# A change to a kernel

A Trainium2 kernel in raw Bass. Each change is traced through the code before it is run; then its result is given, and at the end why.

## The inputs

From the reference program:

~~~python
kernel_name = 'mk_gnn_preln_d4_gnn_r32_1f10a5'
~~~

The reference program's inputs, by name, type and shape:

~~~text
x: float32 [3125, 32]
src: int32 [53125]
dst: int32 [53125]
edge_attr_16: float32 [53125, 16]
edge_type_20: int32 [53125]
L0_gnn_V1: float32 [8, 32, 32]
L0_gnn_a1: float32 [20, 8]
L0_gnn_loop1: float32 [32, 32]
L0_gnn_b1: float32 [32]
L0_gnn_V2: float32 [8, 32, 32]
L0_gnn_a2: float32 [20, 8]
L0_gnn_loop2: float32 [32, 32]
L0_gnn_b2: float32 [32]
L2_gnn_W1f: float32 [80, 64]
L2_gnn_b1f: float32 [64]
L2_gnn_W2f: float32 [64, 32]
L2_gnn_b2f: float32 [32]
L2_gnn_W1b: float32 [80, 64]
L2_gnn_b1b: float32 [64]
L2_gnn_W2b: float32 [64, 32]
L2_gnn_b2b: float32 [32]
L2_gnn_W1n: float32 [64, 64]
L2_gnn_b1n: float32 [64]
L2_gnn_W2n: float32 [64, 32]
L2_gnn_b2n: float32 [32]
L3_gnn_Wq: float32 [32, 32]
L3_gnn_Wk: float32 [32, 32]
L3_gnn_Wv: float32 [32, 32]
L3_gnn_Wo: float32 [32, 32]
~~~

## The kernel

This version passes the check below. Parts that the changes do not touch are left out, as marked.

~~~python
from contextlib import ExitStack
import concourse.bass as bass
from concourse import mybir
ALU = mybir.AluOpType
ACT = mybir.ActivationFunctionType
F32 = mybir.dt.float32
BF16 = mybir.dt.bfloat16
F16 = mybir.dt.float16
I32 = mybir.dt.int32
U32 = mybir.dt.uint32
AX_X = mybir.AxisListType.X
P = 128
N = 3125
E = 53125
R = 20
NBASIS = 8
F = 32
# ... lines 18 to 21 left out
NB = (N + P - 1) // P
NP_ = NB * P
# ... lines 24 to 29 left out
BUFS = 5
# ... lines 31 to 65 left out
def build(nc, a, out):
    ctx = ExitStack()
    def sb(stack, name, shape, dt=F32):
        return stack.enter_context(nc.sbuf_tensor(name, shape, dt))
# ... lines 70 to 86 left out
    with ctx:
        d = {
            "sorted": nc.dram_tensor("sorted_edges", ((T + 1) * P, REC), F32, kind="Internal").ap(),
            "messages": nc.dram_tensor("message_table", (NP_ * R, F), F32, kind="Internal").ap(),
            "nodes": nc.dram_tensor("node_table", (NP_, F), F32, kind="Internal").ap(),
            "type_rows": nc.dram_tensor("type_rows", (T, P), F16, kind="Internal").ap(),
            "src_rows": nc.dram_tensor("source_rows", (T, P), F16, kind="Internal").ap(),
            "kv": nc.dram_tensor("kv_table", (NP_, 2 * F), F32, kind="Internal").ap(),
        }
        s = {
# ... lines 97 to 100 left out
            "ones": sb(ctx, "ones", [P, P]),
# ... lines 102 to 108 left out
            "dcol": sb(ctx, "dst_columns", [1, 2, T], I32),
# ... lines 110 to 112 left out
            "node": sb(ctx, "node_numbers", [P, NB]),
            "lane": sb(ctx, "lane_number", [P, 1]),
        }
        s["moved"] = {name: [ctx.enter_context(nc.semaphore(f"{name}_moved{b}")) for b in range(max(BUFS, RBUFS))]
# ... lines 117 to 134 left out
def sort_edges(nc, a, s, d, sb, ps, sem):
    with ExitStack() as st:
# ... lines 137 to 144 left out
        with ExitStack() as st2:
# ... lines 146 to 175 left out
            with nc.Block() as block:
# ... lines 177 to 199 left out
                def _(pool):
                    pool.memset(s["ident"][:], 0.0).then_inc(consts, 1)
                    pool.memset(s["identb"][:], 0.0).then_inc(consts, 1)
                    pool.memset(s["ones"][:], 1.0).then_inc(consts, 1)
# ... lines 204 to 228 left out
                def _(dve):
# ... lines 230 to 288 left out
                    dve.tensor_scalar(s["dcol"][:, 0, :], dblk, float(F), None, ALU.mult)
                    dve.tensor_scalar(s["dcol"][:, 1, :], dblk, 1.0, None, ALU.mult)
                @block.tensor
                def _(pe):
                    pe.wait_ge(consts, 11)
                    pe.wait_ge(counts_ready, 1)
                    pe.matmul(pcnt[:, 0:NB], s["ones"][0:EP, :], cnt[:], start=True, stop=True)
# ... lines 296 to 298 left out
                    pe.matmul(pcol[0:NB, 0:1], upto[0:1, :], s["ones"][0:1, 0:1], start=True, stop=True)\
                        .then_inc(cols, 1)
                    pe.wait_ge(tmap, 1)
                    pe.matmul(pdb[0:1, 0:T], s["ones"][0:NB, 0:1], past, start=True, stop=True)\
# ... lines 303 to 331 left out
def edge_indices(s, d, sb, sem, st):
    f = sb(st, "index_scratch", [P, T])
    back = [sem(st, f"records_back{c}") for c in range(PARTS)]
    vs, ready = (sem(st, f"index_{n}") for n in ("steps", "ready"))
# ... lines 336 to 384 left out
TURNS = (NB + 3) // 4
def relation_weights(a, sb, sem, st, layer):
    V = sb(st, f"basis{layer}", [F, NBASIS, F])
    coef = sb(st, f"coef{layer}", [F, R * NBASIS])
    W = sb(st, f"w_rel{layer}", [F, R, F])
    Wt = sb(st, f"w_rel_term{layer}", [F, R, F])
    w_in, wstep, w_ready = (sem(st, f"{n}{layer}") for n in ("w_in", "wsteps", "w_ready"))
    def load(sp):
        sp.dma_start(V[:], a[f"L0_gnn_V{layer}"].rearrange("b i o -> i b o")).then_inc(w_in, 16)
        sp.dma_start(coef[:], a[f"L0_gnn_a{layer}"].rearrange("(z r) b -> z (r b)", z=1)
                     .to_broadcast([F, R * NBASIS])).then_inc(w_in, 16)
    def make(eng):
        w = Steps(eng, wstep)
        eng.wait_ge(w_in, 32)
        c3 = coef[:].rearrange("p (r b) -> p r b", b=NBASIS)
        for b in range(NBASIS):
            target = W if b == 0 else Wt
            cb = c3[:, :, b].unsqueeze(2).to_broadcast([F, R, F])
            vb = V[:, b, :].unsqueeze(1).to_broadcast([F, R, F])
            w.done(eng.tensor_tensor(target[:], cb, vb, ALU.mult))
            if b:
                w.done(eng.tensor_tensor(W[:], W[:], Wt[:], ALU.add))
        eng.sem_inc(w_ready, 1)
    return W, load, make, w_ready
def table_stage(nc, a, s, d, sb, ps, sem, st, layer, W, w_ready):
    half = R * F // 2
    y = [sb(st, f"message_rows{layer}{i}", [P, R * F]) for i in range(2)]
    pt = [ps(st, f"p_turn{layer}{i}", [P, BANK]) for i in range(2)]
    py = [[ps(st, f"p_message{layer}{i}{j}", [P, BANK]) for j in range(2)] for i in range(2)]
    x_in, x_zeroed = (sem(st, f"{n}{layer}") for n in ("x_in", "x_zeroed"))
    h_ready, vs, ln_var, ln_std = (sem(st, f"{n}{layer}") for n in ("h_ready", "vsteps", "ln_var", "ln_std"))
    turned, taken, made = (sem(st, f"{n}{layer}") for n in ("turned", "taken", "messages_made"))
    got = [sem(st, f"message_copied{layer}{j}") for j in range(2)]
    out = [sem(st, f"message_out{layer}{i}") for i in range(2)]
    def sp_part(sp):
        if layer == 1:
            sp.wait_ge(x_zeroed, 1)
            nodes_in(sp, s["x"], a["x"], x_in)
        for b in range(NB):
            sp.wait_ge(got[0], b + 1)
            sp.wait_ge(got[1], b + 1)
            sp.dma_start(d["messages"].rearrange("(n r) f -> n (r f)", r=R)[b * P:(b + 1) * P, :],
                         y[b % 2][:]).then_inc(out[b % 2], 16)
        sp.wait_ge(out[0], 16 * ((NB + 1) // 2))
        sp.wait_ge(out[1], 16 * (NB // 2))
    def dve_part(dve, beside=lambda b: None):
        v = Steps(dve, vs)
        if layer == 1:
            dve.memset(s["x"][:], 0.0).then_inc(x_zeroed, 1)
            v.done(dve.memset(s["hT"][F:F + 1, :], 1.0))
            dve.wait_ge(x_in, 32)
            norm_vector(dve, s, v, ln_var, ln_std)
        dve.sem_inc(h_ready, 1)
        copy_transposed(dve, dve.tensor_copy, s, pt, turned, taken)
        for b in range(NB):
            dve.wait_ge(made, b + 1)
            if b >= 2:
                dve.wait_ge(out[b % 2], 16 * (b // 2))
            dve.tensor_copy(y[b % 2][:, 0:half], py[b % 2][0][:, 0:half]).then_inc(got[0], 1)
            beside(b)
    def act_part(act, beside=lambda b: None):
        if layer == 1:
            norm_scalar(act, s, ln_var, ln_std)
        for b in range(NB):
            act.wait_ge(made, b + 1)
            if b >= 2:
                act.wait_ge(out[b % 2], 16 * (b // 2))
            act.copy(y[b % 2][:, half:2 * half], py[b % 2][1][:, 0:half]).then_inc(got[1], 1)
            beside(b)
    def pe_part(pe):
        transpose_nodes(pe, s, pt, h_ready, turned, taken)
        pe.wait_ge(taken, TURNS)
        pe.wait_ge(w_ready, 1)
        w2 = W[:].rearrange("p r f -> p (r f)")
        for b in range(NB):
            if b >= 2:
                for j in range(2):
                    pe.wait_ge(got[j], b - 1)
            for j in range(2):
                last = pe.matmul(py[b % 2][j][:, 0:half], s["hT"][0:F, b * P:(b + 1) * P],
# ... lines 465 to 471 stand in the diff
RW = RPT * P
MIDDLE = NP_ // 2
CHUNKS = (T + P - 1) // P
FIFTHS = 5
def edge_rows(s, d, sb, sem, st, pt):
    srcf = sb(st, "source_centred", [P, T])
    typf = sb(st, "type_float", [P, T])
    turned = [sb(st, f"{n}_turned", [P, CHUNKS, P], F16) for n in ("src", "type")]
    ready, done, copied, out = (sem(st, f"edge_rows_{n}") for n in ("ready", "done", "copied", "out"))
    def dve_part(dve):
        dve.tensor_scalar(srcf[:], s["rec"][:, :, SRC], float(-MIDDLE), None, ALU.add).then_inc(ready, 1)
        dve.tensor_copy(typf[:], s["rec"][:, :, TYPE]).then_inc(ready, 1)
        for i in range(2):
            dve.wait_ge(done, i + 1)
            for c in range(CHUNKS):
                m = min(P, T - c * P)
                last = dve.tensor_copy(turned[i][0:m, c, :], pt[0:m, i * BANK + c * P:i * BANK + (c + 1) * P])
            last.then_inc(copied, 1)
    def pe_part(pe):
        for i, x in enumerate((srcf, typf)):
            pe.wait_ge(ready, i + 1)
            for c in range(CHUNKS):
                m = min(P, T - c * P)
                last = pe.transpose(pt[0:m, i * BANK + c * P:i * BANK + (c + 1) * P], x[:, c * P:c * P + m],
                                    s["ident"][:])
            last.then_inc(done, 1)
    def sp_part(sp):
        full = T // P
        for i, n in enumerate(("src_rows", "type_rows")):
            sp.wait_ge(copied, i + 1)
            sp.dma_start(d[n][0:full * P, :].rearrange("(c p) e -> p c e", p=P),
                         turned[i][:, 0:full, :]).then_inc(out, 16)
            sp.dma_start(d[n][full * P:T, :], turned[i][0:T - full * P, full, :]).then_inc(out, 16)
        sp.wait_ge(out, 64)
    return {"dve": dve_part, "pe": pe_part, "sp": sp_part}
def add_up_pass(nc, a, s, d, sb, ps, sem, k, init, finish):
    name = f"rel{k}"
    with ExitStack() as st:
        acc = ps(st, f"{name}_acc", [P, 2 * BANK])
        parts = init(st, acc)
        with ExitStack() as st1:
            rows = [sb(st1, f"{name}_rows{b}", [P, RGT, F]) for b in range(RBUFS)]
            hot = [sb(st1, f"{name}_onehot{b}", [P, RG, P]) for b in range(RBUFS)]
            srcs = [sb(st1, f"{name}_sources{b}", [P, RW], F16) for b in range(RBUFS)]
            typs = [sb(st1, f"{name}_types{b}", [R, RW], F16) for b in range(RBUFS)]
            which = [sb(st1, f"{name}_source_onehot{b}", [P, NB, RW], BF16) for b in range(2)]
            kinds = [sb(st1, f"{name}_type_onehot{b}", [R, RW]) for b in range(2)]
            gT = [sb(st1, f"{name}_picked{b}", [3 * F, RW], BF16) for b in range(2)]
            coef = [sb(st1, f"{name}_coef{b}", [P, RPT, NBASIS]) for b in range(2)]
            terms = sb(st1, f"{name}_terms", [P, RPT, F, NBASIS])
            msg = [sb(st1, f"{name}_messages{b}", [P, RPT, F]) for b in range(2)]
            V = sb(st1, f"{name}_basis_parts", [3 * F, 3, F * NBASIS])
            Vin = sb(st1, f"{name}_basis", [3 * F, NBASIS * F])
            ab = sb(st1, f"{name}_type_coef", [R, NBASIS])
            hs = sb(st1, f"{name}_h_parts", [P, NB, 3, F], BF16)
            pp = [ps(st1, f"p_{name}_picked{b}", [P, BANK]) for b in range(2)]
# ... lines 528 to 541 stand in the diff
                @block.gpsimd
                def _(pool):
                    if k == 1:
                        pool.iota(s["node"][:], pattern=[[P, NB]], base=-MIDDLE, channel_multiplier=1,
                                  allow_small_or_imprecise_dtypes=True).then_inc(parts_ready, 1)
                        pool.iota(s["lane"][:], pattern=[[1, 1]], base=0, channel_multiplier=1,
                                  allow_small_or_imprecise_dtypes=True).then_inc(parts_ready, 1)
                    for g in range(RGROUPS):
                        b = g % RBUFS
                        if k == 1:
                            index["pool"](pool, g)
                        if g >= RBUFS:
                            pool.wait_ge(rows_used, g - RBUFS + 1)
                        for t in range(RGT):
                            pool.indirect_dma_start(
                                out=rows[b][:, t, :], out_offset=None, in_=d["messages"],
                                in_offset=bass.IndirectOffsetOnAxis(
                                    ap=s["idx_msg"][:, g * RG + t:g * RG + t + 1], axis=0)).then_inc(gathered[b], 16)
                @block.sync
                def _(sp):
                    if k == 1:
                        index["sp"](sp)
                    for j in range(3):
                        sp.dma_start(Vin[j * F:(j + 1) * F, :].rearrange("i (b o) -> i b o", o=F),
                                     a[f"L0_gnn_V{k}"].rearrange("b i o -> i b o")).then_inc(basis_in, 16)
                    sp.dma_start(ab[:], a[f"L0_gnn_a{k}"]).then_inc(basis_in, 16)
                    if k == 1:
                        edges["sp"](sp)
                    parts["sp"](sp)
                    for g in range(RGROUPS):
# ... lines 572 to 577 stand in the diff
                            sp.dma_start(x[b][:], d[n].rearrange("(z t) e -> z (t e)", z=1)[:, at:at + RW]
                                         .to_broadcast([m, RW])).then_inc(edge_in[b], 16)
                @block.vector
                def _(dve):
                    v = Steps(dve, steps)
                    v.done(dve.tensor_copy(lanes[:], s["iota"][:]))
                    if k == 1:
                        index["dve"](dve)
                        edges["dve"](dve)
                    v.done(dve.tensor_tensor(s["xc"][:], s["h"][:], top(s["h"][:]), ALU.subtract))
                    v.done(dve.tensor_tensor(s["sq"][:], s["xc"][:], top(s["xc"][:]), ALU.subtract))
                    for j, n in enumerate(("h", "xc", "sq")):
                        last = dve.tensor_copy(hs[:, :, j, :], top(s[n][:]).rearrange("p (b f) -> p b f", f=F))
                    v.done(last)
                    dve.wait_ge(basis_in, 64)
                    v.done(dve.tensor_copy(V[:, 0, :].rearrange("p (o b) -> p o b", b=NBASIS),
                                           Vin[:].rearrange("p (b o) -> p o b", o=F)))
                    v.done(split_parts(dve, v, V[:]))
                    dve.sem_inc(parts_ready, 1)
                    if k == 1:
                        dve.wait_ge(parts_ready, 3)
                    def onehots(g, lo, hi):
                        b = g % RBUFS
                        if g >= RBUFS and lo == 0:
                            dve.wait_ge(used, g - RBUFS + 1)
                        last = dve.tensor_tensor(hot[b][:, lo:hi, :], lanes[:].unsqueeze(1).to_broadcast([P, hi - lo, P]),
                                                 s["dstl"][:, g * RG + lo:g * RG + hi].unsqueeze(2)
                                                 .to_broadcast([P, hi - lo, P]), ALU.is_equal)
                        if hi == RG:
                            last.then_inc(hot_ready, 1)
                    def sources(g, lo, hi):
                        b = g % RBUFS
                        if lo == 0:
                            dve.wait_ge(edge_in[b], 32 * (g // RBUFS) + 32)
                            if g >= 2:
                                dve.wait_ge(pick_done, g - 1)
# ... lines 614 to 620 stand in the diff
                        if g >= 2:
                            dve.wait_ge(coef_done, g - 1)
                        dve.tensor_scalar(kinds[g % 2][:], typs[g % RBUFS][:], s["lane"][0:R, 0:1], None, ALU.is_equal)\
                            .then_inc(kinds_ready, 1)
                    def weigh(g):
                        dve.wait_ge(z_done, g + 1)
                        dve.wait_ge(coef_taken, g + 1)
                        if g >= 1:
                            dve.wait_ge(msg_ready, g)
                        dve.tensor_tensor(terms[:], pz[:, 0:RPT * NBASIS * F]
                                          .rearrange("p (t f b) -> p t f b", b=NBASIS, f=F),
                                          coef[g % 2][:].unsqueeze(2).to_broadcast([P, RPT, F, NBASIS]), ALU.mult)\
                            .then_inc(z_taken, 1)
                    def messages(g):
                        dve.wait_ge(z_taken, g + 1)
                        if g >= 2:
                            dve.wait_ge(used, g - 1)
                        dve.tensor_reduce(msg[g % 2][:], terms[:], AX_X, ALU.add)\
# ... lines 639 to 669 stand in the diff
                        edges["pe"](pe)
                    parts["pe"](pe)
                    regs = [[pe.alloc_register(f"{name}_col{i}{t}") for t in range(RG)] for i in range(3)]
                    def add(g, t, rhs):
                        col = pe.snap(regs[g % 3][t], min_val=0, max_val=(NB - 1) * F)
                        return pe.matmul(acc[:, bass.ds(col, F)], hot[g % RBUFS][:, t, :], rhs,
                                         start=False, stop=True, skip_group_check=True)
# ... lines 677 to 682 stand in the diff
                            last = pe.matmul(pp[g % 2][0:3 * F, 0:RW], hs[:, c].rearrange("p k f -> p (k f)"),
                                             which[g % 2][:, c, :], start=(c == 0), stop=(c == NB - 1))
                        last.then_inc(pick_done, 1)
                    def gathered_messages(g):
                        b = g % RBUFS
                        pe.wait_ge(hot_ready, g + 1)
                        pe.wait_ge(gathered[b], 16 * RGT * (g // RBUFS) + 16 * RGT)
                        for t in range(RGT):
                            last = add(g, t, rows[b][:, t, :])
                        last.then_inc(rows_used, 1)
                    def coefficients(g):
                        pe.wait_ge(kinds_ready, g + 1)
                        if g >= 1:
                            pe.wait_ge(coef_taken, g)
                        for t in range(RPT):
                            last = pe.matmul(pc[:, t * NBASIS:(t + 1) * NBASIS], kinds[g % 2][:, t * P:(t + 1) * P],
                                             ab[:], start=True, stop=True)
                        last.then_inc(coef_done, 1)
                    def basis_products(g):
                        pe.wait_ge(pick_taken, g + 1)
                        if g >= 1:
                            pe.wait_ge(z_taken, g)
                        for t in range(RPT):
                            for j in range(3):
                                last = pe.matmul(pz[:, t * NBASIS * F:(t + 1) * NBASIS * F],
                                                 gT[g % 2][:, t * P:(t + 1) * P], top(V[:])[:, j, :],
                                                 start=(j == 0), stop=(j == 2))
                        last.then_inc(z_done, 1)
                    def picked_messages(g):
                        pe.wait_ge(msg_ready, g + 1)
                        for t in range(RPT):
                            last = add(g, RGT + t, msg[g % 2][:, t, :])
                        last.then_inc(used, 1)
                    for g in range(RGROUPS):
# ... lines 717 to 727 stand in the diff
        pe.matmul(bank, s["ones"][0:1, :], zeros[0:1, :], start=True, stop=True, skip_group_check=True)
def relational_layers(nc, a, s, d, sb, ps, sem):
    def layer(k, after, load=None, **more):
        with ExitStack() as st0:
            loop = sb(st0, f"w_loop{k}", [F + 1, F])
            loop_in = sem(st0, f"loop_in{k}")
            def init(st, acc):
                def sp_part(sp):
                    sp.dma_start(loop[0:F, :], a[f"L0_gnn_loop{k}"]).then_inc(loop_in, 16)
                    sp.dma_start(loop[F:F + 1, :], a[f"L0_gnn_b{k}"].rearrange("(z f) -> z f", z=1))\
                        .then_inc(loop_in, 16)
                    if load:
                        load(sp)
                def pe_part(pe):
                    pe.wait_ge(loop_in, 32)
                    for b in range(NB):
                        pe.matmul(acc[:, b * F:(b + 1) * F], s["hT"][:, b * P:(b + 1) * P], loop[:],
                                  start=(b * F % BANK == 0), stop=True, skip_group_check=True)
                return {"sp": sp_part, "pe": pe_part, **more}
            add_up_pass(nc, a, s, d, sb, ps, sem, k, init, after)
    def after_first(st, acc):
        with ExitStack() as st2:
            front = table_stage(nc, a, s, d, sb, ps, sem, st2, 2, W, w_ready)
            with nc.Block() as block:
                @block.vector
                def _(dve):
                    dve.tensor_scalar(s["h"][:], acc[:, 0:NB * F], 0.0, None, ALU.max)\
                        .then_inc(relu_done, 1)
                    dve.wait_ge(relu_done, 1)
                    front["dve"](dve)
                block.sync(front["sp"])
                block.scalar(front["act"])
                block.tensor(front["pe"])
    with ExitStack() as st:
        relu_done = sem(st, "relu_done")
        W, load_weights, make_weights, w_ready = relation_weights(a, sb, sem, st, 2)
        layer(1, after_first, load=load_weights, dve=make_weights)
    layer(2, lambda st, acc: residual_norm(nc, s, d, sb, ps, sem, "a", acc))
def residual_norm(nc, s, d, sb, ps, sem, tag, acc):
    with ExitStack() as st:
        vs, ln_var, ln_std, h_ready, h_out = (sem(st, f"{n}_{tag}") for n in
                                              ("res_steps", "ln_var", "ln_std", "h_ready", "h_out"))
        with nc.Block() as block:
            @block.vector
            def _(dve):
                v = Steps(dve, vs)
                v.done(dve.tensor_tensor(s["x"][:], acc[:, 0:NB * F], s["x"][:], ALU.add))
                norm_vector(dve, s, v, ln_var, ln_std)
                dve.sem_inc(h_ready, 1)
            @block.scalar
            def _(act):
                norm_scalar(act, s, ln_var, ln_std)
            @block.sync
            def _(sp):
                sp.wait_ge(h_ready, 1)
                sp.dma_start(d["nodes"].rearrange("(b p) f -> p b f", p=P),
                             s["h"][:].rearrange("p (b f) -> p b f", f=F)).then_inc(h_out, 16)
                sp.wait_ge(h_out, 16)
def sum_layer(nc, a, s, d, sb, ps, sem, more):
    G, PT, bufs = 11, 3, 4
    rounds = T // G // bufs
    assert rounds * bufs * G == T
    GT = G - PT
    with ExitStack() as st:
        zeros = sb(st, "sum_zeros", [1, BANK])
        hpart = sb(st, "sum_h_parts", [P, 3, NB * F])
        node = s["node"]
        zeroed, vs = (sem(st, f"sum_{n}") for n in ("zeroed", "steps"))
        with ExitStack() as st2:
            rows = [sb(st2, f"sum_rows{b}", [P, GT, F]) for b in range(bufs)]
            ibuf = [sb(st2, f"sum_index{b}", [P, GT], U32) for b in range(bufs)]
            hot = [sb(st2, f"sum_onehot{b}", [P, GT, P]) for b in range(bufs)]
            hotb = [sb(st2, f"sum_onehot_bf16_{b}", [P, PT, P], BF16) for b in range(bufs)]
            srcs = [sb(st2, f"sum_sources{b}", [P, PT * P], F16) for b in range(bufs)]
            which = [sb(st2, f"sum_source_onehot{b}", [P, NB, PT * P], BF16) for b in range(2)]
            picked = [sb(st2, f"sum_picked{b}", [P, PT * 3 * F], BF16) for b in range(2)]
            acc = ps(st2, "sum_acc", [P, 2 * BANK])
            pp = [ps(st2, f"p_sum_picked{b}", [P, BANK]) for b in range(2)]
            gathered = s["moved"]["sum"]
            src_in = [sem(st2, f"sum_sources_in{b}") for b in range(bufs)]
            indexed, hot_ready, which_ready, used, go, pick_done, pick_taken, src_used = (
                sem(st2, f"sum_{n}") for n in ("indexed", "onehot_ready", "source_onehot_ready", "used", "waits",
                                               "pick_done", "pick_taken", "sources_used"))
            with nc.Block() as block:
# ... lines 812 to 824 left out
                def _(sp):
                    with sp.Fori(0, rounds) as i:
                        for b in range(bufs):
                            sp.wait_ge(src_used, i * bufs + b + 1)
                            sp.dma_start(srcs[b][:], d["src_rows"].rearrange("(z t) e -> z (t e)", z=1)
# ... lines 830 to 833 left out
                def _(dve):
# ... lines 835 to 839 left out
                    for i in range(rounds):
                        for b in range(bufs):
                            g = i * bufs + b
                            dve.wait_ge(used, g + 1)
# ... lines 844 to 851 left out
                            dve.wait_ge(pick_done, g + 1)
                            for c in range(NB):
                                last = dve.tensor_scalar(which[b % 2][:, c, :], srcs[b][:], node[:, c:c + 1], None,
# ... lines 855 to 860 left out
                def _(act):
                    for i in range(rounds):
                        for b in range(bufs):
                            act.wait_ge(pick_done, i * bufs + b + 1 + 2)
                            act.copy(picked[b % 2][:], pp[b % 2][:, 0:PT * 3 * F]).then_inc(pick_taken, 1)
                @block.tensor
                def _(pe):
                    pe.sem_inc(used, bufs)
                    pe.sem_inc(pick_done, 2)
                    pe.wait_ge(zeroed, 2)
                    clear_acc(pe, s, zeros, [acc[:, 0:BANK], acc[:, BANK:2 * BANK]])
                    regs = [pe.alloc_register(f"sum_col{t}") for t in range(G)]
                    for i in range(rounds):
                        for b in range(bufs):
                            g = i * bufs + b
                            pe.load(regs, s["dcol"][0:1, 0, bass.ds(g * G, G)])
                            pe.wait_ge(which_ready, g + 1)
                            for t in range(PT):
                                for c in range(NB):
                                    last = pe.matmul(pp[b % 2][:, t * 3 * F:(t + 1) * 3 * F],
                                                     which[b % 2][:, c, t * P:(t + 1) * P],
                                                     top(hpart[:])[:, :, c * F:(c + 1) * F],
                                                     start=(c == 0), stop=(c == NB - 1))
                            last.then_inc(pick_done, 1)
                            pe.wait_ge(gathered[b], i * (16 * GT) + 16 * GT)
                            for t in range(GT):
                                col = pe.snap(regs[t], min_val=0, max_val=(NB - 1) * F)
                                pe.matmul(acc[:, bass.ds(col, F)], hot[b][:, t, :], rows[b][:, t, :],
                                          start=False, stop=True, skip_group_check=True)
                            pe.wait_ge(pick_taken, g + 1)
                            for t in range(PT):
                                col = pe.snap(regs[GT + t], min_val=0, max_val=(NB - 1) * F)
                                for k in range(3):
                                    last = pe.matmul(acc[:, bass.ds(col, F)], hotb[b][:, t, :],
                                                     picked[b % 2][:, (3 * t + k) * F:(3 * t + k + 1) * F],
                                                     start=False, stop=True, skip_group_check=True)
                            last.then_inc(used, 1)
# ... lines 898 to 901 left out
def flow_front(nc, a, s, sb, sem, st):
    f = {
# ... lines 904 to 911 left out
        "iotaj": sb(st, "iota_j", [P, QJ], F16),
# ... lines 913 to 918 left out
    w_in, w_zero, steps, const = (sem(st, f"flow_{n}") for n in ("weights_in", "w2_zeroed", "front_steps", "iota_made"))
# ... lines 920 to 939 left out
    def dve_part(dve):
        v = Steps(dve, steps)
# ... lines 942 to 960 left out
def flow_layer(nc, a, s, d, sb, ps, sem, front):
# ... lines 962 to 964 left out
    with ExitStack() as st:
# ... lines 966 to 970 left out
        with ExitStack() as st2:
# ... lines 972 to 985 left out
            (h_parts, vs, indexed, hot_ready, used, go, ot_done, ot_copied, q_done, q_copied, ea_copied, xt_done,
             xt_copied, h_done, hid_ready, m_done, ms, msg_ready, m_taken) = (
                sem(st2, f"flow_{n}") for n in
                ("h_parts", "steps", "indexed", "hot_ready", "used", "waits", "ot_done", "ot_copied", "q_done",
                 "q_copied", "ea_copied", "xt_done", "xt_copied", "h_done", "hid_ready", "m_done", "mstep",
                 "msg_ready", "m_taken"))
            gathered = s["moved"]["flow"]
            with nc.Block() as block:
# ... lines 994 to 1005 left out
                def _(dve):
# ... lines 1007 to 1010 left out
                    def indices_and_onehots(i, g, b):
                        dve.wait_ge(used, g + 1)
# ... lines 1013 to 1019 left out
                    def messages(i, g, b):
                        dve.wait_ge(m_done, g + 1)
                        dve.tensor_tensor(M[b][:, 0], pH[:, 0:2 * G * F].rearrange("p (t f) -> p t f", f=2 * F),
                                          b2[:].unsqueeze(1).to_broadcast([P, G, 2 * F]), ALU.add).then_inc(m_taken, 1)
                        source_onehot(g, b, 0)
                        dve.wait_ge(m_taken, g + 2)
                        dve.tensor_scalar(M[b][:, 0], M[b][:, 0], 0.0, None, ALU.max).then_inc(ms, 1)
                        source_onehot(g, b, 1)
                        dve.wait_ge(ms, g * MS + 1)
                        dve.tensor_tensor(M[b][:, 1], M[b][:, 0], top(M[b][:, 0]), ALU.subtract).then_inc(ms, 1)
                        source_onehot(g, b, 2)
                        dve.wait_ge(ms, g * MS + 2)
                        dve.tensor_tensor(M[b][:, 2], M[b][:, 1], top(M[b][:, 1]), ALU.subtract).then_inc(ms, 1)
                        source_onehot(g, b, 3)
                        for k in range(3):
                            if k == 2:
                                dve.wait_ge(ms, g * MS + MS)
                            last = dve.tensor_tensor(
                                S[b][:, :, k, :].rearrange("p t (q f) -> p t q f", q=4),
                                top(M[b][:, k])[:, :, F:2 * F].unsqueeze(2).to_broadcast([P, G, 4, F]),
                                qm[:, bass.ds(g * G, G), :].unsqueeze(3).to_broadcast([P, G, 4, F]), ALU.mult)
                        last.then_inc(msg_ready, 1)
                    def step(i, k):
                        stage(indices_and_onehots, i, k, 0)
                        stage(messages, i, k, 2)
                    pipeline(dve, rounds, step, 2)
                @block.scalar
                def _(act):
# ... lines 1048 to 1053 left out
                    def hidden(i, g, b):
                        act.wait_ge(h_done, g + 1)
                        act.activation(H[:], pH[:], ACT.Relu).then_inc(hid_ready, 1)
# ... lines 1057 to 1071 left out
                def _(pe):
                    regs = [[pe.alloc_register(f"flow_col{b}{t}") for t in range(G)] for b in range(BUFS)]
                    def col(b, t):
                        return pe.snap(regs[b][t], min_val=0, max_val=(NB - 1) * F)
# ... lines 1076 to 1080 left out
                    def pick_destinations(i, g, b, products):
                        if products[0] == 0:
                            pe.load(regs[b], s["dcol"][0:1, 0, bass.ds(g * G, G)])
                            pe.wait_ge(ot_copied, g + 1)
                        for n in products:
                            t, k = divmod(n, 3)
                            last = pe.matmul(pQ[:, t * F:(t + 1) * F], OT[:, t, :],
                                             top(hpart[:])[:, k, bass.ds(col(b, t), F)], start=(k == 0), stop=(k == 2))
# ... lines 1089 to 1107 left out
                    def add_up(i, g, b, products):
                        if products[0] == 0:
                            pe.wait_ge(msg_ready, g + 1)
                        for n in products:
                            t, k = divmod(n, 3)
                            pe.matmul(accF[:, bass.ds(col(b, t), F)], hot[b][:, t, :], top(M[b][:])[:, k, t, 0:F],
                                      start=False, stop=True, skip_group_check=True)
                            for lo, hi in ((0, BANK), (BANK, QJ)):
                                last = pe.matmul(accB[:, lo:hi], S[b][:, t, k, :],
                                                 J[b][:, t, lo:hi], start=False, stop=True, skip_group_check=True)
                        if products[-1] == 3 * G - 1:
                            last.then_inc(used, 1)
                    pe.wait_ge(h_parts, 1)
                    pe.sem_inc(used, BUFS)
# ... lines 1122 to 1136 left out
        with ExitStack() as st2:
# ... lines 1138 to 1141 left out
            vs, b_ready, b_turned, b_taken, t_turned, t_taken, h_done, h_ready, o_done, ln_var, ln_std, x_ready, h_out = (
                sem(st2, f"node_{n}") for n in ("steps", "back_ready", "back_turned", "back_taken", "turned", "taken",
                                                "hidden_done", "hidden_ready", "out_done", "ln_var", "ln_std",
                                                "x_ready", "h_out"))
            with nc.Block() as block:
# ... lines 1147 to 1168 left out
                def _(act):
                    for c in range(TURNS):
                        n = min(4, NB - 4 * c) * P
                        act.wait_ge(h_done, c + 1)
                        act.activation(HT[0:HID, 4 * P * c:4 * P * c + n], po[0:HID, (c % 2) * BANK:(c % 2) * BANK + n],
                                       ACT.Relu, bias=bn1[:, 0:1]).then_inc(h_ready, 1)
# ... lines 1175 to 1210 left out
def attention_layer(nc, a, s, d, out, sb, ps, sem):
    with ExitStack() as st:
# ... lines 1213 to 1276 left out
        with ExitStack() as st2:
# ... lines 1278 to 1282 left out
            away = [sb(st2, f"att_mask{b}", [P, G, P], BF16) for b in range(BUFS)]
# ... lines 1284 to 1294 left out
            (indexed, hot_ready, go, ot_done, ot_copied, q_done, vs, parts_ready, parts_turned, parts_copied,
             score_done, max_ready, rows_done, gap_ready, e_ready, msg_ready, o_done, o_copied, max_kept, go_pe,
             tparts_ready, mparts_ready, ts, mst) = (
                sem(st2, f"attp_{n}") for n in
                ("indexed", "hot_ready", "waits", "ot_done", "ot_copied", "q_done", "steps", "parts_ready",
                 "parts_turned", "parts_copied", "score_done", "max_ready", "rows_done", "gap_ready", "e_ready",
                 "msg_ready", "o_done", "o_copied", "max_kept", "tensor_waits",
# ... lines 1302 to 1304 left out
            with nc.Block() as block:
# ... lines 1306 to 1317 left out
                def _(dve):
# ... lines 1319 to 1327 left out
                    def scores(i, g, b):
# ... lines 1329 to 1335 left out
                        split_parts(dve, v, sc[b][:]).then_inc(parts_ready, 1)
# ... lines 1337 to 1351 left out
                    def messages(i, g, b):
                        dve.wait_ge(e_ready, g + 1)
                        v = Steps(dve, mst, g * 2)
                        v.done(dve.tensor_tensor(msg[b][:, 0, :, 0:F].rearrange("p t (h e) -> p t h e", e=DH),
                                                 KV[b][:, :, F:2 * F].rearrange("p t (h e) -> p t h e", e=DH),
                                                 msg[b][:, 0, :, F:OW].unsqueeze(3).to_broadcast([P, G, HEADS, DH]),
                                                 ALU.mult))
                        split_parts(dve, v, msg[b][:]).then_inc(mparts_ready, 1)
                    def step(i, k):
# ... lines 1361 to 1364 left out
                        stage(messages, i, k, 3)
# ... lines 1366 to 1370 left out
                def _(act):
                    def masks(i, g, b):
# ... lines 1373 to 1375 left out
                        act.activation(flat(away[b]), pOT[:], ACT.Identity, scale=-NEG, bias=negb[:, 0:1])\
# ... lines 1377 to 1399 left out
                def _(pe):
                    regs = [pe.alloc_register(f"att_col{t}") for t in range(G)]
# ... lines 1402 to 1406 left out
                    def load_columns(i, g, b):
                        pe.load(regs, s["dcol"][0:1, 0, bass.ds(g * G, G)])
                    def pick_q(i, g, b, tiles):
                        if tiles[0] == 0:
                            pe.wait_ge(ot_copied, g * 2 + 2)
                        for t in tiles:
                            c = pe.snap(regs[t], min_val=0, max_val=(NB - 1) * F)
# ... lines 1414 to 1418 left out
                    def turn_parts(i, g, b):
                        pe.wait_ge(parts_ready, g + 1)
# ... lines 1421 to 1423 left out
                    def masked_scores(i, g, b, t):
# ... lines 1425 to 1428 left out
                        pe.matmul(r, s["identb"][:], away[b][:, t, :].unsqueeze(1).to_broadcast([P, HEADS, P]),
# ... lines 1430 to 1466 left out
        with ExitStack() as st2:
# ... lines 1468 to 1483 left out
            vs, e_ready, rep, gap, wexp, att_ready, turned, taken, o_done, x_ready, x_out = (
                sem(st2, f"join_{n}") for n in ("steps", "edges_ready", "replicated", "gap_ready", "exp_ready",
# ... lines 1486 to 1488 left out
            with nc.Block() as block:
                @block.vector
                def _(dve):
                    v = Steps(dve, vs)
                    v.done(dve.tensor_tensor(s["x"][:], s["x"][:], s["h"][:], ALU.add))
                    v.done(dve.tensor_copy(dblk[:, 0:T], s["dcol"][:, 1, :]))
# ... lines 1495 to 1520 left out
                    regs = [dve.alloc_register(f"last_tile{r}") for r in range(NB)]
                    dve.load(regs, s["last_tile"][:])
                    flat = O[:].rearrange("p t w -> p (t w)")
                    for b in range(NB):
                        at = dve.snap(regs[b], min_val=0, max_val=(T - 1) * OW)
# ... lines 1526 to 1544 left out
                def _(pe):
                    pe.wait_ge(e_ready, 1)
                    pe.matmul(pa[:, 0:NB], s["ones"][0:1, :], s["any_tile"][:], start=True, stop=True)
                    pe.matmul(po[:, 0:T], s["ones"][0:1, :], edge[:, 0:T], start=True, stop=True)
                    pe.matmul(po[:, BANK:BANK + T], s["ones"][0:1, :], edge[:, T:2 * T], start=True, stop=True)\
# ... lines 1550 to 1588 left out
~~~

## The check

Each version is built for the chip and then run in the instruction-level simulator with its race detector on. The run must end, and the outputs must be finite and agree with the reference within bounds. A version can fail by a data race, a semaphore race, a deadlock, NaN or inf, wrong values, a read of memory that it has not written, or a refusal by the build. The simulator fills memory that was never written with NaN and refuses most reads of bytes that still belong to an earlier tile.

## Change 1, to the kernel above

~~~diff
--- before.py
+++ after.py
@@ -465,7 +465,9 @@
                                  w2[:, j * half:(j + 1) * half], start=True, stop=True)
             last.then_inc(made, 1)
     return {"sp": sp_part, "dve": dve_part, "act": act_part, "pe": pe_part}
-RG, RPT, RBUFS = 11, 3, 6
+RG, RPT, RBUFS = 11, 3, 5
+ON_ACT = 8
+ON_DVE = NB - ON_ACT
 RGT = RG - RPT
 RGROUPS = T // RG
 assert RGROUPS * RG == T
@@ -528,14 +530,15 @@
             pz = ps(st1, f"p_{name}_terms", [P, 2 * BANK])
             pc = ps(st1, f"p_{name}_coef", [P, BANK])
             lanes = ps(st1, f"p_{name}_lanes", [P, P])
+            away = sb(st1, f"{name}_distance", [P, ON_ACT, RW], F16)
             gathered = s["moved"][name]
             edge_in = [sem(st1, f"{name}_edge_rows_in{b}") for b in range(RBUFS)]
             (rows_used, hot_ready, which_ready, kinds_ready, pick_done, pick_taken, coef_done, coef_taken, z_done, z_taken,
-             msg_ready, used, basis_in, parts_ready, steps) = (
+             msg_ready, used, basis_in, parts_ready, steps, away_ready, far_ready) = (
                 sem(st1, f"{name}_{n}") for n in
                 ("rows_used", "onehot_ready", "source_onehot_ready", "type_onehot_ready", "pick_done", "pick_taken",
                  "coef_done", "coef_taken", "terms_done", "terms_taken", "messages_ready", "used", "basis_in",
-                 "parts_ready", "steps"))
+                 "parts_ready", "steps", "distance_ready", "far_onehot_ready"))
             edges = edge_rows(s, d, sb, sem, st1, pz) if k == 1 else None
             index = edge_indices(s, d, sb, sem, st1) if k == 1 else None
             with nc.Block() as block:
@@ -572,6 +575,7 @@
                         b = g % RBUFS
                         if g >= RBUFS:
                             sp.wait_ge(which_ready, g - RBUFS + 1)
+                            sp.wait_ge(far_ready, g - RBUFS + 1)
                             sp.wait_ge(kinds_ready, g - RBUFS + 1)
                         at = (g * RG + RGT) * P
                         for n, x, m in (("src_rows", srcs, P), ("type_rows", typs, R)):
@@ -614,7 +618,7 @@
                         for c in range(lo, hi):
                             last = dve.tensor_scalar(which[g % 2][:, c, :], srcs[b][:], s["node"][:, c:c + 1], None,
                                                      ALU.is_equal)
-                        if hi == NB:
+                        if hi == ON_DVE:
                             last.then_inc(which_ready, 1)
                     def types(g):
                         dve.wait_ge(edge_in[g % RBUFS], 32 * (g // RBUFS) + 32)
@@ -639,31 +643,58 @@
                             .then_inc(msg_ready, 1)
                     for g in range(RGROUPS):
                         for n in range(FIFTHS):
-                            sources(g, n * NB // FIFTHS, (n + 1) * NB // FIFTHS)
+                            sources(g, n * ON_DVE // FIFTHS, (n + 1) * ON_DVE // FIFTHS)
                             if n < FIFTHS - 1:
                                 onehots(g, n * RG // (FIFTHS - 1), (n + 1) * RG // (FIFTHS - 1))
-                        if g >= 2:
-                            weigh(g - 2)
+                        if g >= 3:
+                            weigh(g - 3)
                         types(g)
-                        if g >= 2:
-                            messages(g - 2)
+                        if g >= 3:
+                            messages(g - 3)
                         if g == 0 and "dve" in parts:
                             parts["dve"](dve)
-                    for g in range(RGROUPS - 2, RGROUPS):
+                    for g in range(RGROUPS - 3, RGROUPS):
                         weigh(g)
                         messages(g)
                 @block.scalar
                 def _(act):
-                    for g in range(RGROUPS):
+                    if k == 1:
+                        act.wait_ge(parts_ready, 3)
+                    def distances(g):
+                        act.wait_ge(edge_in[g % RBUFS], 32 * (g // RBUFS) + 32)
+                        if g >= 1:
+                            act.wait_ge(far_ready, g)
+                        for c in range(ON_ACT):
+                            last = act.activation(away[:, c, :], srcs[g % RBUFS][:], ACT.Square, scale=-1.0,
+                                                  bias=s["node"][:, ON_DVE + c:ON_DVE + c + 1])
+                        last.then_inc(away_ready, 1)
+                    def far_sources(g):
+                        act.wait_ge(away_ready, g + 1)
+                        if g >= 2:
+                            act.wait_ge(pick_done, g - 1)
+                        act.activation(which[g % 2][:, ON_DVE:NB, :], away[:], ACT.Relu, scale=-1.0,
+                                       bias=s["ones"][:, 0:1]).then_inc(far_ready, 1)
+                    def picked_columns(g):
                         act.wait_ge(pick_done, g + 1)
                         if g >= 2:
                             act.wait_ge(z_done, g - 1)
                         act.copy(gT[g % 2][:], pp[g % 2][0:3 * F, 0:RW]).then_inc(pick_taken, 1)
+                    def coefficients(g):
                         act.wait_ge(coef_done, g + 1)
                         if g >= 2:
                             act.wait_ge(z_taken, g - 1)
                         act.copy(coef[g % 2][:].rearrange("p t b -> p (t b)"), pc[:, 0:RPT * NBASIS])\
                             .then_inc(coef_taken, 1)
+                    distances(0)
+                    far_sources(0)
+                    for g in range(RGROUPS):
+                        if g + 1 < RGROUPS:
+                            distances(g + 1)
+                            far_sources(g + 1)
+                        if g >= 1:
+                            coefficients(g - 1)
+                        picked_columns(g)
+                    coefficients(RGROUPS - 1)
                 @block.tensor
                 def _(pe):
                     if k == 1:
@@ -677,6 +708,7 @@
                     def pick(g):
                         pe.load(regs[g % 3], s["dcol"][0:1, 0, g * RG:(g + 1) * RG])
                         pe.wait_ge(which_ready, g + 1)
+                        pe.wait_ge(far_ready, g + 1)
                         if g >= 2:
                             pe.wait_ge(pick_taken, g - 1)
                         for c in range(NB):
@@ -717,11 +749,13 @@
                         pick(g)
                         gathered_messages(g)
                         coefficients(g)
-                        if g >= 2:
-                            picked_messages(g - 2)
-                        basis_products(g)
-                    picked_messages(RGROUPS - 2)
-                    picked_messages(RGROUPS - 1)
+                        if g >= 1:
+                            basis_products(g - 1)
+                        if g >= 3:
+                            picked_messages(g - 3)
+                    basis_products(RGROUPS - 1)
+                    for g in range(RGROUPS - 3, RGROUPS):
+                        picked_messages(g)
         finish(st, acc)
 def clear_acc(pe, s, zeros, banks):
     for bank in banks:
~~~

### Trace

**Step 1. The diff, hunk by hunk.**
- Constants: `RBUFS` goes from 6 to 5. `ON_ACT = 8` and `ON_DVE = NB - ON_ACT = 17` are new (N=3125 gives NB=25).
- Allocations: `away` is added as [P, 8, 384] F16 in SBUF, with semaphores `away_ready` and `far_ready`.
- SP loads: an added wait on `far_ready`.
- `sources`: the increment of `which_ready` moves to `hi == ON_DVE`.
- DVE loop: fifths run over 17 columns. `weigh` and `messages` lag by 3, not 2, and the tail covers three groups.
- ACT: new `distances` and `far_sources` fill `which[...][:, 17:25]`. `coefficients` is delayed one trip.
- `pick`: an added wait on `far_ready`.
- PE loop: `basis_products` lags by 1 and `picked_messages` by 3, with new tails.

**Step 2. Fewer buffers and the space.** Per partition one slot gives back rows 8·32·4 = 1024, hot 11·128·4 = 5632, srcs 768 and typs 768, in all 8192 bytes. `away` takes 8·384·2 = 6144. SBUF use falls. `s["moved"]` has max(5, 5) = 5 semaphores, and `b = g % RBUFS` stays below 5. No PSUM tensor is added.

**Step 3. Coverage of the 25 columns.** `n * 17 // 5` gives bounds 0, 3, 6, 10, 13, 17, so the last slice has `hi == 17` and `which_ready` rises once per group. ACT writes 17 to 24. The two engines write disjoint columns, and both hold back on `pick_done >= g - 1` from g=2, which covers the product that read `which[g % 2]` two groups earlier. `pick` waits for both counts. Closed by `pe.wait_ge(far_ready, g + 1)`.

**Step 4. Reuse of `away` and `srcs`.** `distances(g)` waits `far_ready >= g`, so `far_sources(g-1)` has finished reading. `far_sources(g)` waits `away_ready >= g + 1`; ACT completes its queue in FIFO order, so the last Square covers the eight. For g=5 the SP waits `far_ready >= 1`, which implies group 0's distances were done, before refilling `srcs[0]`. That reuse is ordered.

**Step 5. First reads on ACT.** In layer 1 `s["node"]` comes from the Pool iota; `act.wait_ge(parts_ready, 3)` needs both iotas and the DVE increment, so the node numbers exist. In layer 2 they come from an earlier block. `s["ones"]` is memset in `sort_edges`. The bias operands are [P, 1] pointers in SBUF, which an ACTIVATE takes.

**Step 6. The arithmetic of the new one-hot.** Node numbers for columns 17 to 24 run from 576 to 1599, and sources are centred by -1600. The square of the difference is 0 on a match and at least 1 otherwise, and `Relu(1 - d²)` gives 1 or 0. But d reaches 3199, so d² reaches about 10,000,000, while F16 ends at 65504. From |d| = 256 on, the F16 store overflows, to infinity if the conversion does not saturate. The next affine then gives -inf and Relu should give 0, so the one-hot would still be right. Whether the simulator objects to an infinite intermediate is not settled by the printed lines, and the Trainium skill does not say how this conversion overflows. This stays open as a possible earlier failure.

**Step 7. Can the new lags lock?** Take g=10.
- PE trip 10 runs `pick(10)`, gathered messages, `coefficients(10)`, `basis_products(9)`, `picked_messages(7)`.
- `coefficients(10)` needs `coef_taken >= 10`, which ACT gives in its trip 10 after `far_sources(11)`; that one needs `pick_done >= 10`, from `pick(9)`. ACT's `coefficients(9)` also needs `z_taken >= 8`, from `weigh(7)` in DVE trip 10.
- `weigh(7)` needs `z_done >= 8` (`basis_products(7)`, PE trip 8) and `coef_taken >= 8` (ACT trip 8).
- `basis_products(9)` needs `z_taken >= 9`, that is `weigh(8)` in DVE trip 11. DVE reaches it after `sources(11)`, wanting `pick_done >= 10`, and `onehots(11)`, wanting `used >= 7` (`picked_messages(6)`, PE trip 9). `weigh(8)` wants `z_done >= 9`, from PE trip 9.

Every need points to an earlier event. At the end, `weigh(37)` to `weigh(39)` and the three last `picked_messages` pair up if T=440 and RGROUPS=40; T's line is left out, but the pattern does not depend on its value. No cycle appears.

**Step 8. Double buffers under the lags.** `gT[g % 2]` is rewritten after `z_done >= g - 1`, so after `basis_products(g-2)`. `coef[g % 2]` waits `z_taken >= g - 1`. `pz` waits `z_taken >= g`. `msg[g % 2]` waits `used >= g - 1`. `hot[b]` for g=5 waits `used >= 1`; `rows` wait on `rows_used`. These counts still name the right last readers.

**Step 9. Registers of the PE.** Is any per-group state guarded by program order only? Yes: `regs = [[pe.alloc_register(...) for t in range(RG)] for i in range(3)]`, three sets, untouched by the diff. `pick(g)` executes `pe.load(regs[g % 3], s["dcol"][0:1, 0, g * RG:(g + 1) * RG])`, and `add(g, t, rhs)` takes `pe.snap(regs[g % 3][t], ...)` at the point of use.
- Before: trip g loads set g % 3 and then uses set (g-2) % 3. With three sets these differ.
- After, trip 3: `pick(3)` loads set 0 with the columns of tiles 33 to 43. Then `picked_messages(3 - 3)` calls `add(0, 8..10, ...)`, which snaps `regs[0][8..10]`. These now hold the columns of tiles 41 to 43, not 8 to 10.
- Trip 10: `pick(10)` loads set 1; `picked_messages(7)` reads set 1 and gets group 10's columns.
- The tail, taking 40 groups: groups 37, 38 and 39 use sets 1, 2 and 0, last loaded by themselves, so only these are right.

Loading and snapping are on one engine in program order, so this is no race. The value is simply that of another group.

**Step 10. Does the wrong column matter?** `col` chooses the destination block in `acc[:, bass.ds(col, F)]`. The edges are sorted and spread over 25 blocks, so a block spans about 17 tiles, and tiles 33 apart usually belong to different blocks. `hot[g % RBUFS]` and `msg[g % 2]` are still the old group's, so three of eleven tiles in nearly every group add their messages to another node block. The sums are finite and well off, in both layers. `min_val` and `max_val` still hold, so no access leaves `acc`.

**Step 11. Weighing.** The space, the waits and the buffer reuse close. The register sets do not: `picked_messages(g - 3)` after `pick(g)` meets `regs[g % 3]` already overwritten, on every schedule. The F16 overflow of step 6 could be reported sooner as an infinity on the way, but that depends on a check not shown, and the result after Relu would be harmless. The forecast is wrong values, with infinity as the second candidate.

Verdict before the run: it gives wrong values (chance of passing: 3 in 100).

### Result

The version produced NaN or inf.

~~~text
NonfiniteError: rel1_distance has 340943 nonfinite elements, 86.70628865559897%
~~~

## Trying a fix

Step 6: `rel1_distance` is `away` in layer 1, 128·8·384 = 393216 elements, of which 340943 overflowed F16. BF16 has the range, and keeps 0 and 1 exact. Step 9's fault remains behind it; `picked_messages` must load its own three columns, needing no more registers.

~~~diff
--- before.py
+++ after.py
@@ -531,5 +531,5 @@
             pc = ps(st1, f"p_{name}_coef", [P, BANK])
             lanes = ps(st1, f"p_{name}_lanes", [P, P])
-            away = sb(st1, f"{name}_distance", [P, ON_ACT, RW], F16)
+            away = sb(st1, f"{name}_distance", [P, ON_ACT, RW], BF16)
             gathered = s["moved"][name]
             edge_in = [sem(st1, f"{name}_edge_rows_in{b}") for b in range(RBUFS)]
@@ -707,5 +707,5 @@
                                          start=False, stop=True, skip_group_check=True)
                     def pick(g):
-                        pe.load(regs[g % 3], s["dcol"][0:1, 0, g * RG:(g + 1) * RG])
+                        pe.load(regs[g % 3][0:RGT], s["dcol"][0:1, 0, g * RG:g * RG + RGT])
                         pe.wait_ge(which_ready, g + 1)
                         pe.wait_ge(far_ready, g + 1)
@@ -742,4 +742,5 @@
                         last.then_inc(z_done, 1)
                     def picked_messages(g):
+                        pe.load(regs[g % 3][RGT:RG], s["dcol"][0:1, 0, g * RG + RGT:(g + 1) * RG])
                         pe.wait_ge(msg_ready, g + 1)
                         for t in range(RPT):
~~~

In BF16 the largest square, about 10,000,000, is finite, a match stays 0 and every other square stays at least 1, so Relu still gives an exact one-hot. `away` keeps its 6144 bytes. Each group now reads columns loaded for itself, and the register count stays 33. The waits and lags close as in steps 7 and 8. The remaining risk is the split load or an ordering fault that the early stop hid; a pass is likely. Chance of passing: 87 in 100.

The patched version passed the check.

The run confirms that the patched lines pass together. It ran the BF16 line and the split load only jointly, so neither is proven alone, and the register fault never showed in a result; the patched version was not run on a chip. The patch cures both and keeps every lag and buffer, at the price of one more `pe.load` per group. The cause's "must load its own three columns" is too strong: a fourth register set would also separate `pick(g)` from `picked_messages(g - 3)`.

## Why change 1 failed

The deciding rule is the printed check, which lists "NaN or inf" among the failures; the message shows that it reaches a scratch tensor. Before the change the source one-hot stored no square: `is_equal` compared sources and node numbers directly. The register sets were protected by a lag of two groups with three sets; a lag of three, with `pick(g)` ahead of `picked_messages(g - 3)` in the trip, needs a fourth set or a fresh load before the use.

On a chip, `Relu(1 - inf)` would likely still give 0, and so would a saturated 65504. Harm from this fault is not settled (not run).

The trace in hindsight. Step 6 reached the cause with the right numbers, then left it open as not settled by the printed lines. Step 11 ranked it second because it "depends on a check not shown". The check section lists "NaN or inf" as a failure of its own, beside the demand that the outputs be finite; it does not say in words that scratch tensors count, but it gave reason to rank the infinity first. Step 11 granted that the infinity could be reported sooner, but did not let the order decide: `distances(0)` runs before the PE's first `pick`, while the register fault of step 9 first acts at `pick(3)` and shows only in results.

Step 9's fault is real by the code, though the failing run stopped before showing it.

To carry over. When a change stores a computed value in a narrower dtype, compare its largest magnitude with the range of that dtype (65504 for F16, here against the largest square), and treat an infinite scratch value as a failure where the check forbids inf on the way, even if a later Relu would remove it.
